# A change to a kernel

A Trainium2 kernel in raw Bass. Each change is traced through the code before it is run; then its result is given, and at the end why.

## The inputs

From the reference program:

~~~python
kernel_name = 'mk_gnn_ffn_d2_gnn_r8_3bb911'
~~~

The reference program's inputs, by name, type and shape:

~~~text
x: float32 [12500, 256]
src: int32 [212500]
dst: int32 [212500]
edge_weight: float32 [212500]
L0_gnn_W1: float32 [256, 64]
L0_gnn_b1: float32 [64]
L0_gnn_W2: float32 [64, 32]
L0_gnn_b2: float32 [32]
L0_gnn_Wd1: float32 [32, 64]
L0_gnn_bd1: float32 [64]
L0_gnn_Wd2: float32 [64, 256]
L0_gnn_bd2: float32 [256]
L0_ffn_sW1: float32 [256, 256]
L0_ffn_sb1: float32 [256]
L0_ffn_sW2: float32 [256, 128]
L0_ffn_sb2: float32 [128]
L0_ffn_sW3: float32 [128, 256]
L0_ffn_sb3: float32 [256]
L0_ffn_eW1: float32 [4, 256, 128]
L0_ffn_eb1: float32 [4, 128]
L0_ffn_eW2: float32 [4, 128, 64]
L0_ffn_eb2: float32 [4, 64]
L0_ffn_eW3: float32 [4, 64, 256]
L0_ffn_eb3: float32 [4, 256]
L0_ffn_gW: float32 [256, 4]
L0_ffn_gb: float32 [4]
L1_gnn_W: float32 [256, 256]
L1_gnn_attn_l: float32 [8, 32]
L1_gnn_attn_r: float32 [8, 32]
L1_ffn_attention_mask: float32 [8, 1, 1, 512]
L1_ffn_wr: float32 [256, 1]
L1_ffn_br: float32 [1]
L1_ffn_w1: float32 [256, 1024]
L1_ffn_b1: float32 [1024]
L1_ffn_w2: float32 [1024, 256]
L1_ffn_b2: float32 [256]
~~~

## The kernel

This version passes the check below. Parts that the changes do not touch are left out, as marked.

~~~python
import numpy as np
import concourse.bass as bass
from concourse import mybir
from contextlib import ExitStack
F32, BF16, I32 = mybir.dt.float32, mybir.dt.bfloat16, mybir.dt.int32
ALU, ACT, AX = mybir.AluOpType, mybir.ActivationFunctionType, mybir.AxisListType
P = 128
N, D = 12500, 256
E = 212500
TILES = -(-E // P)
TB = -(-TILES // P)
GW = 4
WIN = -(-N // P)
GROUPS = -(-WIN // GW)
W = GROUPS * GW
NP = W * P
SECT = 8
UNROLL = 4 * SECT
BLOCKS = -(-(TILES + WIN - 1) // UNROLL)
STEPS = BLOCKS * UNROLL
QUAD = 4
WBITS = 7
assert W <= 1 << WBITS
SB = -(-STEPS // P)
SP = SB * P
assert (STEPS - 1) - (TILES - 1) < W
CH1, CH2 = 64, 32
HEADS, HD = 8, 32
# ... lines 29 to 34 left out
ds = bass.ds
class Own:
    def __init__(self, eng, sem):
        self.eng, self.sem, self.base, self.k = eng, sem, 0, 0
    def did(self, ins):
        ins.then_inc(self.sem, 1)
        self.k += 1
    def wait(self, back=0):
        self.eng.wait_ge(self.sem, self.base + self.k - back)
    def then(self, ins):
        self.did(ins)
        self.wait()
    def start(self):
        return self.base + self.k
    def turn(self, start, it, per):
        self.base, self.k = start + it * per, 0
    def finish(self, start, times, per):
        assert self.k == per, (self.k, per)
        self.base, self.k = start + times * per, 0
# ... lines 54 to 58 left out
class Phase:
# ... lines 60 to 68 left out
    def sb(self, name, shape, dt=F32):
        return self.stack.enter_context(self.nc.sbuf_tensor(f"{self.name}_{name}", shape, dt))
    def ps(self, name, shape, dt=F32):
        return self.stack.enter_context(self.nc.psum_tensor(f"{self.name}_{name}", shape, dt))
    def sem(self, name):
        self.sems.append(self.nc.alloc_semaphore(f"{self.name}_{name}"))
        return self.sems[-1]
# ... lines 76 to 79 left out
def constants(nc, K):
    with Phase(nc, "const") as ph:
        made, fixed = ph.sem("made"), ph.sem("fixed")
# ... lines 83 to 85 left out
        def _(pool):
            pool.memset(K.ident[:, :], 0.0).then_inc(made, 1)
            pool.iota(K.iota[:, :], [[1, P]], base=0, channel_multiplier=0,
# ... lines 89 to 102 stand in the diff
    with Phase(nc, "sch") as ph:
        dti, sti = ph.sb("dti", [P, TB, P], I32), ph.sb("sti", [P, TB, P], I32)
        et = ph.sb("et", [P, TB, 3 * P])
# ... lines 106 to 109 left out
        cmp_ = ph.sb("cmp", [P, TB, SP], BF16)
        tcol = ph.sb("tcol", [P, SB], I32)
        nwin = ph.sb("nwin", [P, SB])
# ... lines 113 to 118 stand in the diff
        CH = SP // 4
        rowp = ph.ps("rowp", [1, 4, 512])
        colp = ph.ps("colp", [P, 512])
        tp = [ph.ps(f"tp{i}", [P, 3 * P]) for i in range(3)]
        padded, loaded = ph.sem("padded"), ph.sem("loaded")
        iotas, chain = ph.sem("iotas"), ph.sem("chain")
# ... lines 125 to 132 stand in the diff
        last = E - full - rest * P
        arrays = [(dst, dti), (src, sti), (ew, et[:, :, 2 * P:3 * P])]
        @block.sync
        def _(sp):
# ... lines 137 to 146 left out
            sp.dma_start(K.etd.rearrange("(b p) f -> p b f", p=P), et[:, :, :]).then_inc(et_stored, 16)
            sp.wait_ge(key_ready, 1)
            for edge in (K.keyd[0:P], K.keyd[P + SP * P:]):
# ... lines 150 to 156 stand in the diff
                      allow_small_or_imprecise_dtypes=True).then_inc(iotas, 1)
            pool.iota(pos[:, :], [[P, SB]], base=0, channel_multiplier=1,
                      allow_small_or_imprecise_dtypes=True).then_inc(iotas, 1)
            pool.wait_ge(et_stored, 16)
            pool.wait_ge(tile_ready, 1)
            for i in range(SB):
                pool.indirect_dma_start(out=se[:, i, :], out_offset=None, in_=K.etd,
                                        in_offset=bass.IndirectOffsetOnAxis(ap=tcol[:, i:i + 1], axis=0)
                                        ).then_inc(gathered, 16)
        @block.vector
        def _(dve):
# ... lines 168 to 183 left out
            dve.wait_ge(col_done, 1)
            dve.tensor_copy(tcol[:, :], colp[:, 0:SB]).then_inc(tile_ready, 1)
            own.then(dve.tensor_tensor(K.wcol[:, :], pos[:, :], colp[:, 0:SB], ALU.subtract))
            own.did(dve.tensor_scalar(nwin[:, :], K.wcol[:, :], float(-P), None, ALU.mult))
            dve.wait_ge(row_done, 1)
# ... lines 189 to 197 left out
            dve.wait_ge(gathered, 16 * SB)
            own.then(dve.tensor_scalar(key[:, :, :], se[:, :, P:2 * P], 1.0, None, ALU.add))
            own.then(dve.tensor_tensor(se[:, :, P:2 * P], se[:, :, P:2 * P],
                                       nwin[:, :].unsqueeze(2).to_broadcast([P, SB, P]), ALU.add))
            dve.sem_inc(rel_ready, 1)
            own.then(dve.tensor_scalar(val[:, :, :], se[:, :, P:2 * P], 0.0, None, ALU.is_ge))
# ... lines 204 to 209 stand in the diff
            for i in range(SB):
                for b in range(TB):
                    last_mm = nc.tensor.matmul(colp[:, i:i + 1], cmp_[:, b, i * P:(i + 1) * P], K.onesb[:, 0:1],
                                               start=(b == 0), stop=(b == TB - 1))
            last_mm.then_inc(col_done, 1)
# ... lines 215 to 218 left out
            last_mm.then_inc(row_done, 1)
            pe.wait_ge(rel_ready, 1)
            for i in range(SB):
                if i >= 3:
                    pe.wait_ge(tp_free, i - 2)
# ... lines 224 to 226 left out
                last_mm.then_inc(tp_done, 1)
        @block.scalar
        def _(act):
            for i in range(SB):
                act.wait_ge(tp_done, i + 1)
                src_t = tp[i % 3][:, :].rearrange("p (a s) -> p a s", a=3)
                act.activation(K.edges[:, :, i * P:(i + 1) * P], src_t[:, 0:2, :], ACT.Copy)
                act.activation(K.ew[:, i * P:(i + 1) * P], src_t[:, 2, :], ACT.Copy).then_inc(tp_free, 1)
def degrees(nc, K):
    U, NB = UNROLL // 2, 2 * BLOCKS
    with Phase(nc, "deg") as ph:
        ew3 = ph.sb("ew3", [P, SP, 3], BF16)
        r = ph.sb("r", [P, SP])
        sel = ph.sb("sel", [P, U, P], BF16)
# ... lines 241 to 247 left out
        pt = [ph.ps(f"pt{i}", [P, P]) for i in range(2)]
        pw = ph.ps("pw", [P, W])
        split, chain = ph.sem("split"), ph.sem("chain")
        sel_free, sel_ready, part_free = (ph.sem(x) for x in ("sel_free", "sel_ready", "part_free"))
        summed, turned, turn_kept, deg_done, rooted = (ph.sem(x) for x in ("summed", "turned", "turn_kept", "deg_done",
                                                                  "rooted"))
        safe = ph.sem("safe")
# ... lines 255 to 257 left out
        def _(dve):
# ... lines 259 to 265 left out
            dve.tensor_copy(ew3[:, :, 2], r[:, :]).then_inc(split, 1)
            with dve.Fori(0, NB) as b:
                for k in range(U):
# ... lines 269 to 272 left out
                    if k % HALF == HALF - 1:
                        ins.then_inc(sel_ready, 1)
# ... lines 275 to 337 left out
def rstd_of(nc, K):
    with Phase(nc, f"rstd{nc.next_id()}") as ph:
        eps, eps_ready, rooted, chain = ph.sb("eps", [P, 1]), ph.sem("eps_ready"), ph.sem("rooted"), ph.sem("chain")
# ... lines 341 to 359 left out
        zeroed, chain, passed = ph.sem("zeroed"), ph.sem("chain"), ph.sem("passed")
# ... lines 361 to 384 left out
        ins = act.activation(xn[:, i, :], K.x[:, ds(w, 1), :].rearrange("p a c -> p (a c)"), ACT.Identity,
                             bias=K.nmr[:, ds(w, 1)], scale=K.rs[:, ds(w, 1)])
# ... lines 387 to 398 left out
        pm = [ph.ps(f"pm{i}", [P, GW, CH1]) for i in range(2)]
        loaded, normed, turned, kept, mm_done, scaled, stored = (
            ph.sem(x) for x in ("loaded", "normed", "turned", "kept", "mm_done", "scaled", "stored"))
# ... lines 402 to 405 left out
            def body(g, h):
                act.wait_ge(turned, g + 1)
                normal(act, K, xn[h], g, normed)
# ... lines 409 to 428 left out
            def body(g, h):
                dve.wait_ge(turned, g + 3)
                dve.tensor_copy(xt[h][:, :, :], px[h][:, :, :]).then_inc(kept, 1)
                dve.wait_ge(mm_done, g + 1)
                for i in range(GW):
                    w = g * GW + i
                    ins = dve.tensor_scalar(K.acc1[:, ds(w, 1), :].rearrange("p a c -> p (a c)"), pm[h][:, i, :],
                                            K.dis[:, ds(w, 1)], None, ALU.mult)
                ins.then_inc(scaled, 1)
# ... lines 438 to 462 left out
def quad_windows(eng, K, quad):
    return unpack(eng.bass, eng.value_load(K.wpack[0:1, ds(quad, 1)]))
def graph_sum(nc, K, name, table, acc, C):
    RING = 4
    with Phase(nc, name) as ph:
        idx = ph.sb("idx", [P, UNROLL], I32)
        rows = ph.sb("rows", [P, UNROLL, C])
        sel = ph.sb("sel", [P, RING * QUAD, P])
        pm = [ph.ps(f"pm{i}", [P, QUAD, C]) for i in range(RING)]
        gathered = [ph.sem(f"gathered{k}") for k in range(UNROLL)]
        idx_ready, taken, sel_ready, mm_done, added = (
            ph.sem(x) for x in ("idx_ready", "taken", "sel_ready", "mm_done", "added"))
# ... lines 475 to 519 left out
        ins = dve.scalar_tensor_tensor(out=u[:, i, :], in0=acc[:, ds(w, 1), :].rearrange("p a c -> p (a c)"),
                                       scalar=K.dis[:, ds(w, 1)], in1=bias, op0=ALU.mult, op1=ALU.add)
# ... lines 522 to 528 left out
        pt = [ph.ps(f"pt{i}", [CH1, GW * P]) for i in range(2)]
        pm = [ph.ps(f"pm{i}", [P, GW, CH2]) for i in range(2)]
        loaded, summed, relued, turned, kept, mm_done, scaled, stored, passed = (
            ph.sem(x) for x in ("loaded", "summed", "relued", "turned", "kept", "mm_done", "scaled", "stored",
                                "passed"))
# ... lines 534 to 539 left out
            def body(g, h):
                if not (isinstance(g, int) and g == GROUPS - 1):
                    dve.wait_ge(relued, g + 2)
                    scaled_sums(dve, K, u[1 - h], K.acc1, bt[:, :], g + 1).then_inc(summed, 1)
                dve.wait_ge(mm_done, g + 3)
                for i in range(GW):
                    w = g * GW + i
                    ins = dve.tensor_scalar(K.acc2[:, ds(w, 1), :].rearrange("p a c -> p (a c)"), pm[h][:, i, :],
                                            K.dis[:, ds(w, 1)], None, ALU.mult)
                ins.then_inc(scaled, 1)
# ... lines 550 to 555 left out
            def body(g, h):
                act.wait_ge(summed, g + 1)
                act.wait_ge(turned, g + 1)
                act.activation(v[h][:, :, :], u[h][:, :, :], ACT.Relu).then_inc(relued, 1)
                act.wait_ge(turned, g + 3)
                act.wait_ge(mm_done, g + 1)
                act.activation(ht[h][:, :], pt[h][:, :], ACT.Copy).then_inc(kept, 1)
# ... lines 563 to 596 left out
        pt = ph.ps("pt", [CH2, GW * P])
        pd = ph.ps("pd", [CH1, GW * P])
        po = [ph.ps(f"po{i}", [P, GW, D]) for i in range(2)]
        loaded, summed, relued, turned, z_kept, d_done, d_kept, o_done, sig_done, used, ones_set, chain, passed = (
            ph.sem(x) for x in ("loaded", "summed", "relued", "turned", "z_kept", "d_done", "d_kept", "o_done",
                                "sig_done", "used", "ones_set", "chain", "passed"))
# ... lines 603 to 635 left out
            def body(g, h):
                act.wait_ge(summed, g + 1)
                act.activation(v[h][:, :, :], u[h][:, :, :], ACT.Relu).then_inc(relued, 1)
                act.wait_ge(turned, g + 1)
                act.activation(zt[:, :], pt[:, :], ACT.Copy).then_inc(z_kept, 1)
                act.wait_ge(d_done, g + 1)
                act.activation(dt[0:CH1, :], pd[:, :], ACT.Relu, bias=b1t[:, 0:1]).then_inc(d_kept, 1)
                act.wait_ge(o_done, g + 1)
                act.wait_ge(used, g + 1)
                act.activation(sg[h][:, :, :], po[h][:, :, :], ACT.Sigmoid).then_inc(sig_done, 1)
# ... lines 646 to 663 left out
FFN_RING = 9
# ... lines 665 to 698 left out
        S = {x: ph.sem(x) for x in names}
# ... lines 700 to 836 left out
            def columns(g, h):
                dve.wait_ge(S["turned"], g + 1)
                dve.tensor_copy(xt[h][:, :, :], px[:, :, :]).then_inc(S["xt_kept"], 1)
# ... lines 840 to 867 left out
                dve.sem_inc(S["weighed"], 1)
# ... lines 869 to 879 left out
                dve.sem_inc(S["added"], 1)
# ... lines 881 to 883 left out
def project(nc, K, w, al, ar):
    with Phase(nc, "proj") as ph:
        WC, H1 = D + 2 * HEADS, HD + 1
        wt = ph.sb("wt", [P, 2, WC])
        at = ph.sb("at", [P, 2, D])
# ... lines 889 to 893 left out
        pf = ph.ps("pf", [P, GW, 512])
        loaded, normed, turned, kept, mm_done, f_kept, chain, w_ready, a2_kept, spilled = (
            ph.sem(x) for x in ("loaded", "normed", "turned", "kept", "mm_done", "f_kept", "chain", "w_ready",
                                "a2_kept", "spilled"))
        stored = [ph.sem(f"stored{i}") for i in range(2)]
        block = ph.block()
        @block.sync
        def _(sp):
# ... lines 902 to 908 left out
            def body(g, h):
                sp.wait_ge(f_kept, g + 2)
                rows = slice_rows(g)
                sp.dma_start(K.ftd[rows, :].rearrange("(w p) c -> p w c", p=P), ft[h][:, :, 0:RW]).then_inc(stored[h], 16)
# ... lines 913 to 920 left out
            def body(g, h):
                act.wait_ge(turned, g + 1)
                normal(act, K, xn[h], g, normed)
                act.wait_ge(mm_done, g + 2)
                act.wait_ge(stored[h], (g - h) * 8 + 16)
                act.wait_ge(a2_kept, g + 1)
                heads = ft[h][:, :, 0:HEADS * H1].rearrange("p w (h d) -> p w h d", d=H1)
                act.activation(heads[:, :, :, 0:HD], pf[:, :, 0:D].rearrange("p w (h d) -> p w h d", d=HD), ACT.Copy)
                act.activation(ft[h][:, :, HEADS * H1:RW + HEADS], pf[:, :, D:WC], ACT.Copy).then_inc(f_kept, 1)
            over_groups(act, body)
        @block.tensor
        def _(pe):
# ... lines 933 to 935 left out
            def body(g, h):
# ... lines 937 to 945 left out
                ins.then_inc(mm_done, 1)
            over_groups(pe, body)
        @block.vector
        def _(dve):
# ... lines 950 to 957 left out
            for h in range(2):
                heads = ft[h][:, :, 0:HEADS * H1].rearrange("p w (h d) -> p w h d", d=H1)
                dve.memset(heads[:, :, :, HD], 1.0).then_inc(a2_kept, 1)
            def body(g, h):
                dve.wait_ge(turned, g + 3)
                dve.wait_ge(mm_done, g + 1)
                dve.tensor_copy(xt[h][:, :, :], px[h][:, :, :]).then_inc(kept, 1)
                dve.wait_ge(f_kept, g + 2)
                dve.tensor_copy(K.a2[:, ds(g * GW, GW), :], ft[h][:, :, RW:RW + HEADS]).then_inc(a2_kept, 1)
# ... lines 967 to 969 left out
def segment_flags(nc, K):
    with Phase(nc, "flag") as ph:
# ... lines 972 to 975 left out
        loaded, chain, made, stored = (ph.sem(x) for x in ("loaded", "chain", "made", "stored"))
        block = ph.block()
        @block.sync
        def _(sp):
# ... lines 980 to 984 left out
            sp.wait_ge(made, 1)
            sp.dma_start(K.fld.rearrange("(b p) e -> p b e", p=P), flb[:, :, :]).then_inc(stored, 16)
            for i in range(2):
                sp.dma_start(K.thd[i, :].rearrange("(b p) -> p b", p=P), th[:, i, :]).then_inc(stored, 16)
            sp.wait_ge(stored, 48)
        @block.vector
        def _(dve):
# ... lines 992 to 996 left out
            own.did(dve.tensor_copy(flb[:, :, 0:P + 1], fl[:, :, :]))
            for i in range(2):
                own.did(dve.tensor_reduce(th[:, i, :], fl[:, :, i:i + P], AX.X, ALU.min))
# ... lines 1000 to 1016 stand in the diff
        mx, my = ph.sb("mx", [P, P]), ph.sb("my", [P, P])
        th = ph.sb("th", [1, 2, HEADS, SLOT])
        rv = ph.sb("rv", [1, 2, HEADS * SLOT + 1])
        ro = ph.sb("ro", [1, 2, HEADS * SLOT + 1])
        rc = ph.sb("rc", [1, 2, SEGS, HEADS])
# ... lines 1022 to 1083 stand in the diff
                act.activation(idx[:, j * SECT:(j + 1) * SECT], K.edges[:, 0, ds(section * SECT, SECT)], ACT.Copy
# ... lines 1085 to 1098 stand in the diff
                    ins = act.activation(
                        rv[0:1, d, 0:HEADS * SLOT].rearrange("a (h s) -> a s h", s=SLOT)[:, 1 - d:SLOT - d, :],
                        pr[:, d, :].rearrange("a (s h) -> a s h", h=HEADS), ACT.Copy)
                ins.then_inc(row_kept, 1)
            def carries(n):
                act.wait_ge(row_scanned, n + 1)
                act.activation(rc[:, :, :, :],
# ... lines 1106 to 1124 stand in the diff
                n = b + 1
# ... lines 1126 to 1145 stand in the diff
            mm, turn_ = nc.tensor.matmul, nc.tensor.transpose
# ... lines 1147 to 1170 stand in the diff
                pe.wait_ge(local_done, n + 1)
                mm(pr[:, 0, :], mx[:, P - 1:P], K.ident[:, :], start=True, stop=True)
                mm(pr[:, 1, :], mx[:, 0:1], K.ident[:, :], start=True, stop=True).then_inc(row_done, 1)
            def carries_turned(n):
                pe.wait_ge(carry_kept, n + 1)
                for d in range(2):
                    ins = mm(pc[:, d:d + 1], rc[0:1, d, :, :].rearrange("a s h -> a (s h)"), K.ones[0:1, 0:1],
                             start=True, stop=True)
                ins.then_inc(col_done, 1)
# ... lines 1180 to 1231 stand in the diff
            own = Own(dve, chain)
# ... lines 1233 to 1246 stand in the diff
                dve.wait_ge(fl_loaded, n * 16 + 16)
                own.wait()
                dve.wait_ge(x_turned, n + 1)
                own.then(scan(my[:, :], fl[:, 0:P], px, NEG, ALU.add, ALU.max))
                scan(mx[:, ::-1], fl[:, P:0:-1], my[:, ::-1], NEG, ALU.add, ALU.max).then_inc(local_done, 1)
            def along(n):
                dve.wait_ge(th_loaded, n * 32 + 32)
                own.wait()
                dve.wait_ge(row_kept, n + 1)
                width = HEADS * SLOT
                flat = lambda d: th[0:1, d, :, :].rearrange("a h s -> a (h s)")
                own.did(scan(ro[0:1, 0, 1:width + 1], flat(0), rv[0:1, 0, 0:width], NEG, ALU.add, ALU.max))
                own.then(scan(ro[0:1, 1, 0:width][:, ::-1], flat(1)[:, ::-1], rv[0:1, 1, 0:width][:, ::-1], NEG,
                              ALU.add, ALU.max))
# ... lines 1261 to 1266 stand in the diff
                own.then(scan(my[:, :], fl[:, 0:P], mx[:, :], cc[:, 0:1], ALU.add, ALU.max))
                scan(mx[:, ::-1], fl[:, P:0:-1], my[:, ::-1], cc[:, 1:2], ALU.add, ALU.max).then_inc(m_ready, 1)
# ... lines 1269 to 1275 stand in the diff
                own.did(tt(uv[:, 0, 0:P], flat, a2[:, :], ALU.add))
                own.did(tt(uv[:, 1, 0:P], pmx, a2[:, :], ALU.add))
                own.did(tt(uv[0:1, 1, e], pmx[0:1, first], a2[0:1, first], ALU.add))
                own.wait(back=3)
                own.then(tt(uv[0:1, 0, e], uv[0:1, 0, e], a2[0:1, first], ALU.add))
                own.then(dve.scalar_tensor_tensor(out=uv[:, :, :], in0=uv[:, :, :], scalar=0.2, in1=uv[:, :, :],
                                                  op0=ALU.mult, op1=ALU.max))
                tt(df[:, :], uv[:, 0, :], uv[:, 1, :], ALU.subtract).then_inc(d_ready, 1)
            def weigh(b, i, q):
# ... lines 1285 to 1295 stand in the diff
                counts = [b * SEGS + (q * QUAD + QUAD + k) for k in range(QUAD)]
                for a in at:
                    dve.lower_ap(a)
# ... lines 1299 to 1362 stand in the diff
    K.x = K.acc[:, :, :, :].rearrange("p w h d -> p w (h d)")[:, :, 0:D]
    with Phase(nc, "elu") as ph:
        xg = [ph.sb(f"xg{i}", [P, GW, D]) for i in range(2)]
# ... lines 1366 to 1370 left out
        loaded = [ph.sem(f"loaded{i}") for i in range(2)]
        chain, low_ready, exped, used, passed = (ph.sem(x) for x in ("chain", "low_ready", "exped", "used", "passed"))
# ... lines 1373 to 1376 left out
            def body(g, h):
                sp.wait_ge(used, g + 1)
                sp.dma_start(xg[h][:, :, :], K.xd[slice_rows(g), :].rearrange("(w p) c -> p w c", p=P)
                             ).then_inc(loaded[h], 16)
# ... lines 1381 to 1403 left out
        def _(act):
            def body(g, h):
                act.wait_ge(low_ready, g + 1)
                act.activation(e[:, :, :], m[:, :, :], ACT.Exp).then_inc(exped, 1)
            over_groups(act, body)
    rstd_of(nc, K)
def choose(nc, K, wr, br):
    BITS = 16
    with Phase(nc, "top") as ph:
# ... lines 1413 to 1419 left out
        hit, sure, tie, rank, ones = (ph.sb(x, [P, W]) for x in ("hit", "sure", "tie", "rank", "ones"))
# ... lines 1421 to 1423 left out
        loaded, normed, read, chain, counted, total, lower_ready = (
            ph.sem(x) for x in ("loaded", "normed", "read", "chain", "counted", "total", "lower_ready"))
# ... lines 1426 to 1440 left out
            def body(g, h):
                act.wait_ge(read, g + 1)
                normal(act, K, xn[h], g, normed)
# ... lines 1444 to 1454 left out
        def _(dve):
            own = Own(dve, chain)
            ts, tt = dve.tensor_scalar, dve.tensor_tensor
            dve.wait_ge(loaded, 32)
            start = own.start()
            def body(g, h):
                own.turn(start, g, GW + 1)
                dve.wait_ge(normed, g + 1)
                for i in range(GW):
                    own.did(dve.scalar_tensor_tensor(out=junk[:, i, :], in0=xn[h][:, i, :], scalar=1.0, in1=wrt[:, :],
                                                     op0=ALU.mult, op1=ALU.mult, accum_out=dots[:, i:i + 1]))
                own.wait()
                dve.sem_inc(read, 1)
                own.then(ts(wv[:, ds(g * GW, GW)], dots[:, :], brt[:, 0:1], None, ALU.add))
# ... lines 1469 to 1519 left out
def feed_forward(nc, K, w1, b1, w2, b2, out):
    M = HID // P
    RING = 4
    last = lambda g: isinstance(g, int) and g == GROUPS - 1
    with Phase(nc, "ffn") as ph:
# ... lines 1525 to 1532 left out
        py = ph.ps("py", [P, GW, D])
        loaded, normed, turned, xt_kept, h_done, h_kept, y_done, y_used, y_ready, chain = (
            ph.sem(x) for x in ("loaded", "normed", "turned", "xt_kept", "h_done", "h_kept", "y_done", "y_used",
                                "y_ready", "chain"))
        stored = [ph.sem(f"stored{i}") for i in range(2)]
        block = ph.block()
        @block.sync
        def _(sp):
# ... lines 1541 to 1553 left out
            first = (GROUPS - 1) * GW * P
# ... lines 1555 to 1566 left out
            def body(g, h):
                if not last(g):
                    act.wait_ge(y_used, g + 1)
                    normal(act, K, xn[1 - h], g + 1, normed)
                for m in range(M):
                    act.wait_ge(h_done, g * M + m + 1)
                    act.activation(h1[:, m, :], ring[m % RING][:, :], ACT.Gelu_apprx_tanh, bias=b1t[:, m:m + 1]
                                   ).then_inc(h_kept, 1)
# ... lines 1575 to 1601 left out
        def _(dve):
            own = Own(dve, chain)
            def columns(g, h):
                dve.wait_ge(turned, g + 1)
                dve.tensor_copy(xt[h][:, :, :], px[:, :, :]).then_inc(xt_kept, 1)
            dve.sem_inc(y_used, 1)
            columns(0, 0)
            def body(g, h):
# ... lines 1610 to 1613 left out
                dve.wait_ge(stored[h], (g - h) * 8 + 16)
# ... lines 1615 to 1625 left out
def build(nc, a, out, until=None, dump=None):
    K = Kept()
    with ExitStack() as stack:
        stack.enter_context(nc.allow_non_contiguous_dma(reason="biases over partitions, a few hundred elements"))
        def sb(name, shape, dt=F32):
            return stack.enter_context(nc.sbuf_tensor(name, shape, dt))
        def dram(name, shape, dt=F32):
            return nc.dram_tensor(name, shape, dt, kind="Internal").ap()
        K.etd = dram("edge_tiles", [TB * P, 3 * P])
        K.keyd = dram("keys", [P + SP * P + P])
        K.t1 = dram("table1", [NP, CH1])
        K.t2 = dram("table2", [NP, CH2])
        K.xd = dram("x_spilled", [NP, D])
# ... lines 1639 to 1647 stand in the diff
        K.wpack = sb("wpack", [1, SP // QUAD], I32)
        K.wcol = sb("wcol", [P, SB])
        K.dis = sb("dis", [P, W])
        K.a2 = sb("a2", [P, W, HEADS])
        K.mv, K.rs, K.nmr = sb("mv", [P, W, 2]), sb("rs", [P, W]), sb("nmr", [P, W])
        constants(nc, K)
        with ExitStack() as stack2:
# ... lines 1655 to 1661 left out
            with nc.sbuf_tensor("acc1", [P, W, CH1], F32) as acc1:
# ... lines 1663 to 1680 left out
        with nc.sbuf_tensor("sums", [P, W, HEADS, HD + 1], F32) as acc:
# ... lines 1682 to 1702 left out
~~~

## The check

Each version is built for the chip and then run in the instruction-level simulator with its race detector on. The run must end, and the outputs must be finite and agree with the reference within bounds. A version can fail by a data race, a semaphore race, a deadlock, NaN or inf, wrong values, a read of memory that it has not written, or a refusal by the build. The simulator fills memory that was never written with NaN and refuses most reads of bytes that still belong to an earlier tile.

## Change 1, to the kernel above

~~~diff
--- before.py
+++ after.py
@@ -89,14 +89,16 @@
                       allow_small_or_imprecise_dtypes=True).then_inc(made, 1)
             pool.iota(K.real[:, :], [[P, W]], base=0, channel_multiplier=1,
                       allow_small_or_imprecise_dtypes=True).then_inc(made, 1)
-            pool.wait_ge(made, 3)
+            pool.iota(K.row[:, :], [[1, 1]], base=0, channel_multiplier=1,
+                      allow_small_or_imprecise_dtypes=True).then_inc(made, 1)
+            pool.wait_ge(made, 4)
             pool.affine_select(out=K.ident[:, :], in_=K.ident[:, :], compare_op=ALU.not_equal, fill=1.0, base=0,
                                pattern=[[-1, P]], channel_multiplier=1).then_inc(made, 1)
         @block.vector
         def _(dve):
             dve.memset(K.ones[:, :], 1.0)
             dve.memset(K.onesb[:, :], 1.0)
-            dve.wait_ge(made, 4)
+            dve.wait_ge(made, 5)
             dve.tensor_copy(K.iotab[:, :], K.iota[:, :])
             dve.tensor_scalar(K.real[:, :], K.real[:, :], float(N), None, ALU.is_lt)
 def schedule(nc, K, src, dst, ew):
@@ -113,6 +115,7 @@
         se = ph.sb("se", [P, SB, 3 * P])
         key = ph.sb("key", [P, SB, P])
         val = ph.sb("val", [P, SB, P])
+        relb = ph.sb("relb", [P, SB, P], BF16)
         front = ph.sb("front", [1, P])
         wrow = ph.sb("wrow", [1, SP], I32)
         shifted = ph.sb("shifted", [1, SP // QUAD], I32)
@@ -125,8 +128,8 @@
         et_ready, et_stored = ph.sem("et_ready"), ph.sem("et_stored")
         cmp_done, row_done, col_done = ph.sem("cmp_done"), ph.sem("row_done"), ph.sem("col_done")
         tile_ready, gathered = ph.sem("tile_ready"), ph.sem("gathered")
-        rel_ready, tp_done, tp_free, key_ready, stored = (ph.sem(x) for x in
-                                                          ("rel_ready", "tp_done", "tp_free", "key_ready", "stored"))
+        rel_ready, tp_done, tp_free, key_ready, place_ready, stored = (
+            ph.sem(x) for x in ("rel_ready", "tp_done", "tp_free", "key_ready", "place_ready", "stored"))
         block = ph.block()
         full = (TB - 1) * P * P
         rest = (E - full) // P
@@ -150,7 +153,9 @@
                 sp.dma_start(edge.rearrange("(p e) -> p e", p=1), front[:, :]).then_inc(stored, 16)
             sp.dma_start(K.keyd[P:P + SP * P].rearrange("(b p e) -> p b e", p=P, e=P), key[:, :, :]
                          ).then_inc(stored, 16)
-            sp.wait_ge(stored, 48)
+            sp.wait_ge(place_ready, 1)
+            sp.dma_start(K.reld.rearrange("(b p e) -> p b e", p=P, e=P), relb[:, :, :]).then_inc(stored, 16)
+            sp.wait_ge(stored, 64)
         @block.gpsimd
         def _(pool):
             pool.iota(stepf[:, :], [[1, SP]], base=0, channel_multiplier=0,
@@ -204,6 +209,7 @@
             own.then(dve.tensor_tensor(key[:, :, :], key[:, :, :], val[:, :, :], ALU.mult))
             own.then(dve.tensor_scalar(val[:, :, :], se[:, :, P:2 * P], float(P), None, ALU.is_lt))
             dve.tensor_tensor(key[:, :, :], key[:, :, :], val[:, :, :], ALU.mult).then_inc(key_ready, 1)
+            dve.tensor_copy(relb[:, :, :], se[:, :, P:2 * P]).then_inc(place_ready, 1)
         @block.tensor
         def _(pe):
             pe.wait_ge(cmp_done, TB)
@@ -1000,17 +1006,22 @@
             own.wait()
             dve.sem_inc(made, 1)
 def attention(nc, K):
-    SEGS, SECTS = P // HEADS, 5
+    SEGS, SECTS = P // HEADS, 6
     NB, NQ, SLOTS = STEPS // SEGS, SEGS // QUAD, SECTS * SECT
-    PERIOD, RINGQ = 5, 5
+    PERIOD, PARTS = 3, 3
     H1 = HD + 1
     SLOT = SEGS + 1
-    assert (PERIOD * SEGS) % SLOTS == 0 and NB % PERIOD == 0 and (PERIOD * NQ) % RINGQ == 0
+    WIDTH = HEADS * H1
+    TURNS = NB // PERIOD
+    assert PERIOD * SEGS == SLOTS and SEGS == 2 * SECT and (NB % PERIOD) * 2 < SECTS
     with Phase(nc, "att") as ph:
         idx = ph.sb("idx", [P, SLOTS], I32)
         rows = ph.sb("rows", [P, SLOTS, RW])
-        sel = ph.sb("sel", [P, RINGQ * QUAD, P])
-        sel_t = ph.sb("sel_t", [P, QUAD, P])
+        sel = ph.sb("sel", [P, SEGS, P])
+        bc = ph.sb("bc", [P, SEGS, P], BF16)
+        sel_t = ph.sb("sel_t", [P, SEGS, P], BF16)
+        a2b = ph.sb("a2b", [P, W, PARTS, HEADS], BF16)
+        other = ph.sb("other", [P, PERIOD])
         a1 = ph.sb("a1", [P, SEGS, HEADS])
         a2 = ph.sb("a2", [P, P])
         fl = ph.sb("fl", [P, P + 2], BF16)
@@ -1022,62 +1033,75 @@
         cc = ph.sb("cc", [P, 2])
         uv = ph.sb("uv", [P, 2, P + HEADS])
         df = ph.sb("df", [P, P + HEADS])
-        pw = ph.sb("pw", [P, P + HEADS])
-        minus = ph.sb("minus", [1, HEADS])
+        pe_row = ph.sb("pe_row", [1, HEADS])
         pm = [ph.ps(f"pm{i}", [P, 512]) for i in range(QUAD)]
-        pt = ph.ps("pt", [P, QUAD, P])
+        pwi = ph.ps("pwi", [P, 2, P])
+        pw, count = pwi[:, 0, :], pwi[:, 1, :]
         pxr = ph.ps("pxr", [P, 3, P])
         px, pr = pxr[:, 0, :], pxr[0:1, 1:3, :]
-        pma = ph.ps("pma", [P, 2, P])
-        pmx, pa = pma[:, 0, :], pma[:, 1, :]
+        pma = ph.ps("pma", [P, 4, P])
+        pmx, pa = pma[:, 0, :], pma[:, 1:4, :].rearrange("p a b -> p (a b)")
         pcf = ph.ps("pcf", [P, 2 + HEADS])
         pc, pf = pcf[:, 0:2], pcf[:, 2:2 + HEADS]
         gathered = [ph.sem(f"gathered{k}") for k in range(SECTS)]
-        (idx_ready, taken, sel_ready, weighed, mm_done, added, turned, t_kept, a_done, a1_ready, x_turned, fl_loaded,
-         th_loaded, local_done, row_done, row_kept, row_scanned, carry_kept, col_done, m_ready, m_turned, d_ready,
-         p_ready, f_done, chain, passed, set_up, a2_kept) = (
+        (idx_ready, taken, sel_ready, weighed, mm_done, added, bc_loaded, t_ready, a_done, a1_ready,
+         x_turned, fl_loaded, th_loaded, local_done, row_done, row_kept, row_scanned, carry_kept, col_done, m_ready,
+         m_turned, d_ready, p_ready, f_done, chain, passed, set_up, split, counted, a2_kept) = (
             ph.sem(x) for x in (
-                "idx_ready taken sel_ready weighed mm_done added turned t_kept a_done a1_ready x_turned fl_loaded "
-                "th_loaded local_done row_done row_kept row_scanned carry_kept col_done m_ready m_turned d_ready "
-                "p_ready f_done chain passed set_up a2_kept").split())
+                "idx_ready taken sel_ready weighed mm_done added bc_loaded t_ready a_done a1_ready "
+                "x_turned fl_loaded th_loaded local_done row_done row_kept row_scanned carry_kept col_done m_ready "
+                "m_turned d_ready p_ready f_done chain passed set_up split counted a2_kept").split())
         block = ph.block()
         def blocks(eng, body):
-            with eng.Fori(0, NB // PERIOD - 1) as turn:
+            with eng.Fori(0, TURNS - 1) as turn:
                 for i in range(PERIOD):
                     body(turn, i, True)
-            for i in range(PERIOD):
-                body(NB // PERIOD - 1, i, i < PERIOD - 1)
-        last_but_one = lambda b: isinstance(b, int) and b == NB - 2
+            for b in range((TURNS - 1) * PERIOD, NB):
+                body(b // PERIOD, b % PERIOD, b < NB - 1)
         block_of = lambda turn, i: turn * PERIOD + i
         following = lambda turn, i: (turn + (i + 1) // PERIOD, (i + 1) % PERIOD)
-        slot = lambda i, s: (i * SEGS + s) % SLOTS
-        place = lambda i, q: (i * NQ + q) % RINGQ * QUAD
+        slot = lambda i, s: i * SEGS + s
         @block.sync
         def _(sp):
-            def load(n):
+            def places(n):
+                sp.dma_start(bc[:, :, :].rearrange("p s e -> p (s e)"),
+                             K.reld[ds(n * (SEGS * P), SEGS * P)].unsqueeze(0).to_broadcast([P, SEGS * P])
+                             ).then_inc(bc_loaded, 16)
+            def flags(n):
                 sp.dma_start(fl[:, :], K.fld[ds(n * SEGS, SEGS), :].unsqueeze(1).to_broadcast([SEGS, HEADS, P + 2])
                              ).then_inc(fl_loaded, 16)
                 for d in range(2):
                     sp.dma_start(th[0:1, d, :, 1 - d:SLOT - d],
                                  K.thd[d:d + 1, ds(n * SEGS, SEGS)].unsqueeze(1).to_broadcast([1, HEADS, SEGS])
                                  ).then_inc(th_loaded, 16)
+            places(0)
             sp.wait_ge(set_up, 1)
-            load(0)
+            flags(0)
+            sp.wait_ge(t_ready, 1)
+            places(1)
             def body(turn, i, more):
+                b = block_of(turn, i)
                 if more:
-                    sp.wait_ge(m_ready, block_of(turn, i) + 1)
-                    load(block_of(turn, i) + 1)
+                    sp.wait_ge(m_ready, b + 1)
+                    flags(b + 1)
+                    if not isinstance(b, int) or b + 2 < NB:
+                        sp.wait_ge(t_ready, b + 2)
+                        places(b + 2)
             blocks(sp, body)
         @block.gpsimd
         def _(pool):
+            def section(turn, j):
+                pool.wait_ge(idx_ready, turn * SECTS + j + 1)
+                pool.sem_inc(taken, 1)
+                for k in range(j * SECT, (j + 1) * SECT):
+                    pool.indirect_dma_start(out=rows[:, k, :], out_offset=None, in_=K.ftd,
+                                            in_offset=bass.IndirectOffsetOnAxis(ap=idx[:, k:k + 1], axis=0)
+                                            ).then_inc(gathered[j], 16)
             with pool.Fori(0, STEPS // SLOTS) as turn:
                 for j in range(SECTS):
-                    pool.wait_ge(idx_ready, turn * SECTS + j + 1)
-                    pool.sem_inc(taken, 1)
-                    for k in range(j * SECT, (j + 1) * SECT):
-                        pool.indirect_dma_start(out=rows[:, k, :], out_offset=None, in_=K.ftd,
-                                                in_offset=bass.IndirectOffsetOnAxis(ap=idx[:, k:k + 1], axis=0)
-                                                ).then_inc(gathered[j], 16)
+                    section(turn, j)
+            for j in range(STEPS % SLOTS // SECT):
+                section(STEPS // SLOTS, j)
         @block.scalar
         def _(act):
             def take(section, j):
@@ -1085,14 +1109,11 @@
                                ).then_inc(idx_ready, 1)
             def attention_of(turn, i):
                 for k in range(2):
-                    r, j = divmod(2 * i + k, SECTS)
-                    act.wait_ge(gathered[j], turn * (2 * SECT * 16) + (r + 1) * SECT * 16)
+                    j = 2 * i + k
+                    act.wait_ge(gathered[j], turn * (SECT * 16) + SECT * 16)
                     ins = act.activation(a1[:, k * SECT:(k + 1) * SECT, :],
                                          rows[:, j * SECT:(j + 1) * SECT, HEADS * H1:RW], ACT.Copy)
                 ins.then_inc(a1_ready, 1)
-            def columns(n, q):
-                act.wait_ge(turned, n * NQ + q + 1)
-                act.activation(sel_t[:, :, :], pt[:, :, :], ACT.Copy).then_inc(t_kept, 1)
             def ends(n):
                 act.wait_ge(row_done, n + 1)
                 for d in range(2):
@@ -1106,19 +1127,15 @@
                                ro[0:1, :, 1:HEADS * SLOT + 1].rearrange("a d (h s) -> a d s h", s=SLOT)[:, :, 0:SEGS, :],
                                ACT.Copy).then_inc(carry_kept, 1)
             def weights(n):
-                act.wait_ge(a_done, n + 1)
-                act.activation(a2[:, :], pa, ACT.Copy).then_inc(a2_kept, 1)
                 act.wait_ge(d_ready, n + 1)
-                act.activation(pw[:, :], df[:, :], ACT.Exp).then_inc(p_ready, 1)
-            act.sem_inc(a2_kept, 1)
+                act.activation(pe_row[:, :], df[0:1, P:P + HEADS], ACT.Exp)
+                act.activation(pw, df[:, 0:P], ACT.Exp).then_inc(p_ready, 1)
+            act.activation(count, K.iota[:, :], ACT.Copy).then_inc(counted, 1)
             for j in range(SECTS):
                 take(j, j)
             attention_of(0, 0)
-            columns(0, 0)
             ends(0)
             carries(0)
-            for q in range(1, NQ):
-                columns(0, q)
             weights(0)
             def body(turn, i, more):
                 b = block_of(turn, i)
@@ -1126,20 +1143,15 @@
                 def refill(k):
                     act.wait_ge(mm_done, b * SEGS + (k + 1) * SECT)
                     if not isinstance(turn, int) or 2 * b + k + SECTS < STEPS // SECT:
-                        take(b * 2 + (k + SECTS), (2 * i + k) % SECTS)
+                        take(b * 2 + (k + SECTS), 2 * i + k)
                 if more:
                     attention_of(*following(turn, i))
-                    columns(n, 0)
-                    ends(n)
                 refill(0)
                 if more:
+                    ends(n)
                     carries(n)
-                    columns(n, 1)
-                    columns(n, 2)
-                    columns(n, 3)
+                    weights(n)
                 refill(1)
-                if more:
-                    weights(n)
             blocks(act, body)
         @block.tensor
         def _(pe):
@@ -1147,24 +1159,19 @@
             def heads_turned(n):
                 pe.wait_ge(a1_ready, n + 1)
                 turn_(px, a1[:, :, :].rearrange("p s h -> p (s h)"), K.ident[:, :]).then_inc(x_turned, 1)
-            def turn_quad(n, i, q):
-                pe.wait_ge(sel_ready, n * NQ + q + 1)
-                for k in range(QUAD):
-                    ins = turn_(pt[:, k, :], sel[:, place(i, q) + k, :], K.ident[:, :])
-                ins.then_inc(turned, 1)
-            def own_places(n, q):
-                at = [K.a2[:, ds(w, 1), :].rearrange("p a c -> p (a c)") for w in quad_windows(pe, K, n * NQ + q)]
+            def own_attention(n, q):
+                at = [a2b[:, ds(w, 1), :, :].rearrange("p a c h -> p (a c h)")
+                      for w in quad_windows(pe, K, n * NQ + q)]
                 for a in at:
                     pe.lower_ap(a)
-                return at
-            def own_attention(n, q, at):
-                pe.wait_ge(t_kept, n * NQ + q + 1)
                 if q == 0:
+                    pe.wait_ge(t_ready, n + 1)
+                    pe.wait_ge(a2_kept, n + 1)
                     gate(pe, passed)
-                    pe.wait_ge(a2_kept, n + 1)
                 for k in range(QUAD):
                     s = q * QUAD + k
-                    ins = mm(pa[:, s * HEADS:(s + 1) * HEADS], sel_t[:, k, :], at[k], start=True, stop=True)
+                    ins = mm(pa[:, s * PARTS * HEADS:(s + 1) * PARTS * HEADS], sel_t[:, s, :], at[k], start=True,
+                             stop=True)
                 if q == NQ - 1:
                     ins.then_inc(a_done, 1)
             def ends_turned(n):
@@ -1180,52 +1187,46 @@
             def maxima_turned(n):
                 pe.wait_ge(m_ready, n + 1)
                 turn_(pmx, mx[:, :], K.ident[:, :]).then_inc(m_turned, 1)
-            def factor(n, i):
-                first = sel[0:1, place(i, 0), :]
+            def factor(n):
                 pe.wait_ge(p_ready, n + 1)
-                mm(pf, K.ones[0:1, :], K.ones[0:1, 0:HEADS], start=True, stop=False)
-                mm(pf, first, minus[:, :], start=False, stop=False)
-                mm(pf, first, pw[0:1, P:P + HEADS], start=False, stop=True).then_inc(f_done, 1)
-            def sums(b, i, q):
-                pe.wait_ge(weighed, b * NQ + q + 1)
-                for k in range(QUAD):
-                    pe.wait_ge(added, b * SEGS + (q * QUAD + k + 1))
-                    mm(pm[k][:, 0:HEADS * H1], sel[:, place(i, q) + k, :], rows[:, slot(i, q * QUAD + k), 0:HEADS * H1],
+                pe.wait_ge(sel_ready, n * NQ + 1)
+                mm(pf, sel[0:1, 0, :], pe_row[:, :], start=True, stop=True).then_inc(f_done, 1)
+            def sums(b, i, q, k0=0, k1=QUAD):
+                if k0 == 0:
+                    pe.wait_ge(weighed, b * NQ + q + 1)
+                    pe.wait_ge(sel_ready, b * NQ + q + 1)
+                for k in range(k0, k1):
+                    s = q * QUAD + k
+                    pe.wait_ge(added, b * SEGS + s + 1)
+                    mm(pm[k][:, 0:WIDTH], sel[:, s, :], rows[:, slot(i, s), 0:WIDTH],
                        start=True, stop=True).then_inc(mm_done, 1)
             heads_turned(0)
-            turn_quad(0, 0, 0)
+            pe.wait_ge(split, 1)
+            for q in range(NQ):
+                own_attention(0, q)
             ends_turned(0)
-            own_attention(0, 0, own_places(0, 0))
             carries_turned(0)
             maxima_turned(0)
-            for q in range(1, NQ):
-                turn_quad(0, 0, q)
-                own_attention(0, q, own_places(0, q))
             def body(turn, i, more):
                 b = block_of(turn, i)
-                n, ni = b + 1, (i + 1) % PERIOD
+                n = b + 1
+                factor(b)
+                sums(b, i, 0)
+                sums(b, i, 1)
                 if more:
                     heads_turned(n)
-                factor(b, i)
-                sums(b, i, 0)
-                if more:
-                    turn_quad(n, ni, 0)
+                    own_attention(n, 0)
+                    own_attention(n, 1)
                     ends_turned(n)
-                sums(b, i, 1)
-                if more:
-                    own_attention(n, 0, own_places(n, 0))
-                    carries_turned(n)
-                    turn_quad(n, ni, 1)
+                    own_attention(n, 2)
+                    own_attention(n, 3)
                 sums(b, i, 2)
                 if more:
-                    own_attention(n, 1, own_places(n, 1))
+                    carries_turned(n)
+                sums(b, i, 3, 0, 2)
+                if more:
                     maxima_turned(n)
-                    turn_quad(n, ni, 2)
-                sums(b, i, 3)
-                if more:
-                    own_attention(n, 2, own_places(n, 2))
-                    turn_quad(n, ni, 3)
-                    own_attention(n, 3, own_places(n, 3))
+                sums(b, i, 3, 2, QUAD)
             blocks(pe, body)
         @block.vector
         def _(dve):
@@ -1233,14 +1234,19 @@
             tt, scan = dve.tensor_tensor, dve.tensor_tensor_scan
             own.did(dve.memset(th[:, :, :, :], NEG))
             own.did(dve.memset(rv[:, :, :], NEG))
-            own.did(dve.memset(minus[:, :], -1.0))
             own.then(dve.memset(uv[:, :, P:P + HEADS], 0.0))
             dve.sem_inc(set_up, 1)
             dve.sem_inc(added, QUAD)
-            own.then(dve.memset(K.acc[:, :, :, :], 0.0))
-            def hots(n, i, q):
-                s, at = n * SEGS + q * QUAD, place(i, q)
-                tt(sel[:, at:at + QUAD, :], K.iota[:, :].unsqueeze(1).to_broadcast([P, QUAD, P]),
+            for c in range(PARTS):
+                own.then(dve.tensor_copy(a2b[:, :, c, :], K.a2[:, :, :]))
+                if c < PARTS - 1:
+                    own.then(tt(K.a2[:, :, :], K.a2[:, :, :], a2b[:, :, c, :], ALU.subtract))
+            dve.sem_inc(split, 1)
+            dve.sem_inc(a2_kept, 1)
+            dve.wait_ge(counted, 1)
+            def hots(n, q):
+                s, at = n * SEGS + q * QUAD, q * QUAD
+                tt(sel[:, at:at + QUAD, :], count.unsqueeze(1).to_broadcast([P, QUAD, P]),
                    K.edges[:, 1, ds(s, QUAD)].unsqueeze(2).to_broadcast([P, QUAD, P]), ALU.is_equal
                    ).then_inc(sel_ready, 1)
             def local(n):
@@ -1261,6 +1267,15 @@
                 dve.sem_inc(row_scanned, 1)
                 by_head = lambda t: t.rearrange("a (h s) -> a h s", s=SLOT)
                 own.did(dve.tensor_copy(by_head(rv[0:1, 0, 0:width])[:, :, 0], by_head(ro[0:1, 0, 1:width + 1])[:, :, SEGS]))
+            def columns(n, i):
+                dve.wait_ge(bc_loaded, n * 16 + 16)
+                dve.tensor_scalar(other[:, i:i + 1], bc[:, 0, 0:1], K.row[:, 0:1], None, ALU.not_equal)
+                dve.tensor_scalar(sel_t[:, :, :], bc[:, :, :], K.row[:, 0:1], None, ALU.is_equal).then_inc(t_ready, 1)
+            def joined(n):
+                dve.wait_ge(a_done, n + 1)
+                own.then(dve.tensor_reduce(a2[:, :].rearrange("p (s h) -> p s h", h=HEADS),
+                                           pa.rearrange("p (s c h) -> p s h c", c=PARTS, h=HEADS), AX.X, ALU.add))
+                dve.sem_inc(a2_kept, 1)
             def whole(n):
                 dve.wait_ge(col_done, n + 1)
                 own.then(dve.tensor_copy(cc[:, :], pc))
@@ -1269,7 +1284,6 @@
             def exponents(n):
                 dve.wait_ge(m_turned, n + 1)
                 own.wait()
-                dve.wait_ge(a2_kept, n + 2)
                 flat = a1[:, :, :].rearrange("p s h -> p (s h)")
                 first, e = slice(0, HEADS), slice(P, P + HEADS)
                 own.did(tt(uv[0:1, 0, e], rc[0:1, 0, 0, :], pmx[0:1, first], ALU.min))
@@ -1285,11 +1299,10 @@
                 if q == 0:
                     dve.wait_ge(p_ready, b + 1)
                 s0 = slot(i, q * QUAD)
-                r = rows[:, s0:s0 + QUAD, 0:HEADS * H1].rearrange("p s (h d) -> p s h d", d=H1)
+                r = rows[:, s0:s0 + QUAD, 0:WIDTH].rearrange("p s (h d) -> p s h d", d=H1)
                 p = pw[:, q * QUAD * HEADS:(q + 1) * QUAD * HEADS].rearrange("p (s h) -> p s h", h=HEADS)
                 tt(r, r, p.unsqueeze(3).to_broadcast([P, QUAD, HEADS, H1]), ALU.mult).then_inc(weighed, 1)
             flat_acc = K.acc[:, :, :, :].rearrange("p w h d -> p (w h d)")
-            WIDTH = HEADS * H1
             def places(b, q):
                 ws = quad_windows(dve, K, b * NQ + q)
                 at = [flat_acc[:, ds(w * WIDTH, WIDTH)] for w in ws]
@@ -1299,64 +1312,70 @@
                 for c in counts:
                     dve.compute_val(c)
                 return at, counts
-            def rescale(b, where):
+            def rescale(b, i, where):
                 at, order = where
                 a = at[0].rearrange("p (h d) -> p h d", d=H1)
+                dve.wait_ge(t_ready, b + 1)
                 dve.wait_ge(f_done, b + 1)
                 dve.wait_ge(added, order[0])
-                own.then(tt(a, a, pf.unsqueeze(2).to_broadcast([P, HEADS, H1]), ALU.mult))
-            def made(where):
-                dve.wait_ge(mm_done, where[1][0])
-            def add(b, q, where):
+                own.then(dve.scalar_tensor_tensor(out=a, in0=pf.unsqueeze(2).to_broadcast([P, HEADS, H1]),
+                                                  scalar=other[:, i:i + 1], in1=a, op0=ALU.add, op1=ALU.mult))
+            def add(b, q, where, k0=0, k1=QUAD):
                 at, order = where
-                made(where)
-                for k in range(QUAD):
+                for k in range(k0, k1):
                     dve.wait_ge(added, order[k])
+                    dve.wait_ge(mm_done, order[k] - (QUAD - 1))
                     tt(at[k], at[k], pm[k][:, 0:WIDTH], ALU.add).then_inc(added, 1)
-            PER = 1 + 3 + 2 + 6 + 1
+            PER = 1 + 3 + 1 + 2 + 6 + 1
+            own.did(dve.memset(K.acc[:, :, :, :], 0.0))
             first = own.k
-            hots(0, 0, 0)
+            columns(0, 0)
+            for q in range(NQ):
+                hots(0, q)
             local(0)
-            for q in range(1, NQ):
-                hots(0, 0, q)
             along(0)
+            joined(0)
             whole(0)
-            hots(1, 1, 0)
             exponents(0)
+            weigh(0, 0, 0)
+            columns(1, 1)
             assert own.k - first == PER - 1
             start = own.start()
             def body(turn, i, more):
                 b = block_of(turn, i)
                 n, ni = b + 1, (i + 1) % PERIOD
                 own.turn(start, b, PER)
-                weigh(b, i, 0)
-                if more:
-                    local(n)
                 weigh(b, i, 1)
                 where = places(b, 0)
-                rescale(b, where)
+                rescale(b, i, where)
                 add(b, 0, where)
+                weigh(b, i, 2)
                 if more:
-                    along(n)
-                    hots(n, ni, 1)
-                weigh(b, i, 2)
+                    hots(n, 0)
                 where = places(b, 1)
                 add(b, 1, where)
                 if more:
+                    local(n)
+                weigh(b, i, 3)
+                if more:
+                    hots(n, 1)
+                    along(n)
+                    joined(n)
+                where = places(b, 2)
+                add(b, 2, where)
+                if more:
+                    hots(n, 2)
                     whole(n)
-                    hots(n, ni, 2)
-                weigh(b, i, 3)
-                where = places(b, 2)
-                made(where)
+                where = places(b, 3)
+                add(b, 3, where, 0, 2)
                 if more:
-                    hots(n, ni, 3)
-                add(b, 2, where)
-                where = places(b, 3)
-                add(b, 3, where)
+                    exponents(n)
+                    weigh(n, ni, 0)
+                add(b, 3, where, 2, QUAD)
                 if more:
-                    if not last_but_one(b):
-                        hots(b + 2, (i + 2) % PERIOD, 0)
-                    exponents(n)
+                    hots(n, 3)
+                    if not isinstance(b, int) or b + 2 < NB:
+                        columns(b + 2, (i + 2) % PERIOD)
                     assert own.k == PER
             blocks(dve, body)
 def attended(nc, K):
@@ -1639,9 +1658,10 @@
         K.ftd = dram("ft_rows", [NP, RW])
         K.fld = dram("flags", [SP, P + 2], BF16)
         K.thd = dram("crossings", [2, SP])
+        K.reld = dram("places", [SP * P], BF16)
         K.ident, K.ones, K.iota = sb("ident", [P, P]), sb("ones", [P, P]), sb("iota", [P, P])
         K.onesb, K.iotab = sb("onesb", [P, P], BF16), sb("iotab", [P, P], BF16)
-        K.real = sb("real", [P, W])
+        K.real, K.row = sb("real", [P, W]), sb("row", [P, 1])
         K.sw = sb("sw", [P, W])
         K.iotaw = K.iota[:, 0:W]
         K.edges = sb("edges", [P, 2, SP])
~~~

### Trace

1. Hunks in order.
   - `constants`: a third iota writes `K.row`; the `made` waits become 4 and 5.
   - `schedule`: `relb` (bf16), `place_ready`, a DMA to `K.reld`, `stored` 64.
   - `attention` head: SECTS 6, PERIOD 3, `sel` of 16 places, new `bc`, `sel_t`, `a2b`, `other`, `pe_row`; PSUM `pwi` (`pw`, `count`) replaces `pt`, and `pma` becomes 4×P.
   - SP: `places`, `flags`. Pool: tail sections.
   - ACT: `columns` removed, `pe_row`/`pw`/`count` written, reordered.
   - PE: `turn_quad` removed, bf16 `own_attention`, one-matmul `factor`, `sums` split.
   - DVE: `a2b` split, `columns`, `joined`, new `rescale`, `add`, PER and order.
   - `build`: `K.reld`, `K.row`.

2. Constants. `made` gets ident, iota, real, row = 4, then affine_select = 5. Both waits match. `K.row` [P,1] holds the partition number.

3. Schedule. `relb` copies `se[:, :, P:2 * P]` after the `own.then` that formed it. Could bf16 turn an outside place into 0..127? Integers to 256 are exact, and larger ones round to at least 256. `stored`: 2 edges, key, reld = 4×16 = 64. `relb` row p, block b is step b*128+p, so flat index step*128+e agrees with the later load.

4. Trip counts. TILES 1661, W 100, BLOCKS 55, STEPS 1760, NB 110, TURNS 36. SLOTS 48; 110 % 3 = 2 and 4 < 6. Loop blocks are 0..104, then 105..109 unrolled, `more` false only at 109. Pool: 36*6 + 4 = 220 sections. ACT: 6 initial takes, then `2 * b + k + 6 < 220` stops after section 219 at b=106. The counts agree. `gathered[j]` rises 128 per turn, and the wait is turn*128+128.

5. SBUF, bytes per partition. Attention: idx 192, rows 48*272*4 = 52224, sel 8192, bc 4096, sel_t 4096, a2b 4800, other 12, a1 512, a2 512, fl 260, mx+my 1024, th 1088, rv+ro 2192, rc 1024, cc 8, uv 1088, df 544, pe_row 32: 81896. `sums` 105600. Kept: ident/ones/iota 1536, bf16 pair 512, real 400, row 4, sw 400, edges 14336, wpack 1792, wcol 56, dis 400, a2 3200, mv/rs/nmr 1600: 24236. Total 211732. The Trainium skill's SBUF page gives 224 minus 16 KiB, about 208 KiB. It fits by about 1,100; padding of about twenty tensors could use a few hundred. `K.ew` is not among the kept allocations here; its allocation line is left out, and adding 7168 bytes would overflow. The printed `stack2` scope before `sums` is the only visible place for it, so this stays a small risk.

6. PSUM. Eight tensors: four `pm`, `pwi` 1 KiB, `pxr` 1.5 KiB, `pma` 2 KiB, `pcf`. One bank each gives eight. `pa` needs 16*24 = 384 columns = 3*128.

7. Bank of `pwi`: can ACT write `pw` while DVE reads `count` in `hots`? The write waits for `d_ready` n+1, the last instruction of `exponents(n)`. DVE's next is `weigh(n, ni, 0)`, held by `p_ready` n+1. Earlier `hots` and `weigh(b, i, 3)` reads precede on the in-order DVE. Initially `counted` guards. Closed.

8. Bank of `pma`: PE writes `pa` for n in `own_attention(n,0)`; DVE may still read `pmx` for b. PE waits `t_ready` n+1 = b+2, raised by `columns(b+1)`, which follows `exponents(b)` in body b-1 (for b=0 it follows in the prologue). The `joined(b)` read is covered by `a2_kept` n+1. `maxima_turned(n)` waits for `m_ready` n+1, after `joined(n)`. No overlap.

9. `pcf`: `carries_turned(n)` needs `carry_kept`, hence `along(n)`, after `rescale(b)` read `pf`. `factor(n)` needs `p_ready` n+1, after `whole(n)` read `pc`. `pxr`: ACT reads `pr` after `row_done`, which follows `local_done`; `heads_turned(n)` needs an `a1_ready` that ACT raises after its earlier `ends`. Ordered.

10. `sel` without a ring. `hots(n,0)` follows `add(b,0)`, whose waits reach `mm_done` b*16+4, and `rescale` waited on `f_done`, so both readers of place 0 are done. `hots(n,1)` follows add 1, `hots(n,2)` add 2, `hots(n,3)` the second half of add 3.

11. `added`/`mm_done`: `order[k]` = 16b+4q+4+k, and `order[k] - 3` is step s's own matmul count. PE waits `added` ≥ 16b+s+1; with the initial 4, step s-4 has been added. Step 0: 1 ≤ 4. Step 1759: needs 1760, with 1756 adds + 4 = 1760. Right.

12. `bc`: `places(b+2)` waits for `t_ready` b+2, so `columns(b+1)` has read it. `bc_loaded` for n is 16n+16, one load in flight. Last load n=109 at b=107, and `columns(109)` there too. `sel_t` is rewritten for b+2 after `joined(b+1)` waited on `a_done`. `other` rotates over three columns; `rescale` waits on `t_ready` b+1.

13. Deadlock trace, body b. DVE weighs 1, rescales (PE's `factor(b)` needs `p_ready`, `sel_ready` 4b+1: both present), adds 0, weighs 2, hots, adds 1. PE then runs heads and attention 0,1; DVE `local(n)`; PE `ends_turned`, attention 2,3; ACT `ends` after `refill(0)` (mm_done 16b+8, met). DVE `along`, `joined`, add 2; PE `sums` 2, then carries, then two of quad 3; DVE `whole`, add 3 (0,2), `exponents` after PE `maxima_turned`; ACT `weights`; `weigh(n,0)`; the last two adds; `columns(b+2)` with SP already past `m_ready` b+1. Block 109 skips all n parts. The prologue runs: `split`, `a2_kept` 1 and `t_ready` 1 need no PE work. No cycle.

14. Own counts. Prologue: local 1, along 3, joined 1, whole 2, exponents 6 = 13 = PER-1. The body adds rescale: 14. The accumulator memset precedes `first` and is covered by `own.wait()` in `local(0)`.

15. `a1` is overwritten by `attention_of(n)` after `weights(b)` waited on `d_ready` b+1. `pe_row` for n comes after `exponents(n)`, after `rescale(b)` saw `f_done`. The removed `a2_kept` n+2 wait on DVE is not needed, since DVE itself writes `a2` with `own.then`.

16. Arithmetic. Old factor: 1 - first + first*p. New: (`pf` + `other`)*a gives p on edge 0's node and 1 elsewhere, also if edge 0 lies outside. Three bf16 parts carry about 24 bits, and the reduce over c sums them. `K.a2` is consumed, but exponents read local `a2`.

17. Operands. `hots`, `weigh`, `rescale` and `exponents` each take one PSUM tensor; the matmul pairs bf16 with bf16; ACT writes fp32 to PSUM. Legal.

18. Weighing. No printed fault survives. The riskiest new access is `pw` and `count` sharing a bank, closed by `dve.wait_ge(p_ready, b + 1)` at q == 0. The thin SBUF margin is the main remaining doubt. A pass is expected.

Verdict before the run: it passes the check (chance of passing: 84 in 100).

### Result

The version passed the check. It also gave the right result on a Trainium2 chip.

## Why change 1 passed

A near version failed with a data race:

~~~text
RaceCondition: Single-core race (core 0)
WRITE(att_bc) without proper synchronization with prior op READ(att_bc) which is DVE instruction #10599, but this WRITE is only synchronized with DVE instructions through #10598. The current op is SDMA packets on HWDGE queue of SP (qSPDynamicHW) engines 0,1,2,3,4,5,6,7,8,9,10,11,12,13,14,15 (#85 on engine 0).
[cut]
~~~

From that version to this one:

~~~diff
--- before.py
+++ after.py
@@ -1270,6 +1270,6 @@
             def columns(n, i):
                 dve.wait_ge(bc_loaded, n * 16 + 16)
+                dve.tensor_scalar(other[:, i:i + 1], bc[:, 0, 0:1], K.row[:, 0:1], None, ALU.not_equal)
                 dve.tensor_scalar(sel_t[:, :, :], bc[:, :, :], K.row[:, 0:1], None, ALU.is_equal).then_inc(t_ready, 1)
-                own.then(dve.tensor_scalar(other[:, i:i + 1], bc[:, 0, 0:1], K.row[:, 0:1], None, ALU.not_equal))
             def joined(n):
                 dve.wait_ge(a_done, n + 1)
@@ -1316,4 +1316,5 @@
                 at, order = where
                 a = at[0].rearrange("p (h d) -> p h d", d=H1)
+                dve.wait_ge(t_ready, b + 1)
                 dve.wait_ge(f_done, b + 1)
                 dve.wait_ge(added, order[0])
@@ -1326,5 +1327,5 @@
                     dve.wait_ge(mm_done, order[k] - (QUAD - 1))
                     tt(at[k], at[k], pm[k][:, 0:WIDTH], ALU.add).then_inc(added, 1)
-            PER = 1 + 3 + 1 + 2 + 6 + 1 + 1
+            PER = 1 + 3 + 1 + 2 + 6 + 1
             own.did(dve.memset(K.acc[:, :, :, :], 0.0))
             first = own.k
@@ -1339,5 +1340,5 @@
             weigh(0, 0, 0)
             columns(1, 1)
-            assert own.k - first == PER
+            assert own.k - first == PER - 1
             start = own.start()
             def body(turn, i, more):
@@ -1376,5 +1377,5 @@
                     if not isinstance(b, int) or b + 2 < NB:
                         columns(b + 2, (i + 2) % PERIOD)
-                        assert own.k == PER
+                    assert own.k == PER
             blocks(dve, body)
 def attended(nc, K):
~~~

The easiest place to break is `bc`. It has a single buffer, and SP refills it after only `sp.wait_ge(t_ready, b + 2)`. `columns` reads `bc` twice: once for `other` and once for `sel_t`. The passing version puts the `other` read first and hangs `.then_inc(t_ready, 1)` on the `sel_t` instruction, the last reader.

The near version had them the other way round. The `sel_t` instruction raised `t_ready`, and the `other` read followed under `own.then`, which increments only `chain`; SP's `places` never waits on that. The message fits: the SDMA write to `att_bc` is ordered only through DVE #10598, while the conflicting read is #10599. The message does not name the statements, but the pair is likely the `sel_t` instruction (#10598) and the `other` read (#10599).

The rule comes from the code and the message: a release attached to a compute instruction covers that instruction and the earlier compute ones on that queue, not a later reader. The PSUM page calls the VectorE queue strict FIFO.

Dropping `own.then` also removed the wait behind the write of `other`. `dve.wait_ge(t_ready, b + 1)` in `rescale` replaces it, and `PER` falls from 15 to 14. No run of this ordering without that wait is shown here.

The trace in hindsight. The forecast was right. Step 12 decided it: `t_ready` b+2 comes from `columns(b+1)`, and `rescale` waits on `t_ready` b+1. It says "so `columns(b+1)` has read it" but does not record that `bc` is read twice and that the release sits on the second read, which is the one point the near version breaks. Step 18 named the `pw`/`count` bank as riskiest instead.

Recounted: 211732 bytes with about 1,100 spare, 220 sections, 14 own increments per body, 1756 adds plus 4 for step 1759.

Step 5 rested on a left-out line for `K.ew`. The pass settles that the build found room, and that the schedule in step 13 does not deadlock.

To carry over. When a single buffer is refilled by DMA after one semaphore, list every instruction that reads it and check that the increment is on the last one, on a later compute instruction of that engine, or behind that engine's own wait or explicit drain that covers the last one. A wait on the reading engine's private chain semaphore does not hold back the refilling queue.
